# A change to a kernel

A Trainium2 kernel in raw Bass. Each change is traced through the code before it is run; then its result is given, and at the end why.

## The inputs

The reference program's inputs, by name, type and shape:

~~~text
x: float32 [64, 32, 256]
ctx_1024: float32 [64, 257, 256]
mask_Bx1xS2_ik1: int32 [64, 1, 257]
L0_xattn_Wq: float32 [256, 256]
L0_xattn_bq: float32 [256]
L0_xattn_Wk: float32 [256, 256]
L0_xattn_bk: float32 [256]
L0_xattn_Wv: float32 [256, 256]
L0_xattn_bv: float32 [256]
L0_xattn_Wo: float32 [256, 256]
L0_xattn_bo: float32 [256]
L0_xattn_g0: float32 [256]
L0_xattn_beta0: float32 [256]
L0_attn_W_q: float32 [256, 256]
L0_attn_W_k: float32 [256, 256]
L0_attn_W_v: float32 [256, 256]
L0_attn_W_b: float32 [256, 4]
L0_attn_conv_w_q: float32 [256, 4]
L0_attn_conv_w_k: float32 [256, 4]
L0_attn_conv_w_v: float32 [256, 4]
L0_attn_fir_short_w: float32 [4, 64, 3]
L0_attn_fir_long_w: float32 [4, 64, 31]
L0_attn_W_fuse1: float32 [1024, 512]
L0_attn_b_fuse1: float32 [512]
L0_attn_W_fuse2: float32 [512, 16]
L0_attn_b_fuse2: float32 [16]
L0_attn_others_log_tau: float32 [4]
L0_attn_norm_w: float32 [64]
L0_attn_W_o: float32 [256, 256]
L0_ffn_W1: float32 [8, 1024, 256]
L0_ffn_W2: float32 [8, 256, 1024]
L0_ffn_Wr: float32 [8, 256]
L1_xattn_Wq: float32 [256, 256]
L1_xattn_bq: float32 [256]
L1_xattn_Wk: float32 [256, 256]
L1_xattn_bk: float32 [256]
L1_xattn_Wv: float32 [256, 256]
L1_xattn_bv: float32 [256]
L1_xattn_Wo: float32 [256, 256]
L1_xattn_bo: float32 [256]
L1_attn_Wq: float32 [1024, 256]
L1_attn_Wk: float32 [256, 256]
L1_attn_Wv: float32 [256, 256]
L1_attn_Wo: float32 [256, 1024]
L1_attn_q_norm_w: float32 [64]
L1_attn_k_norm_w: float32 [64]
L1_ffn_gate_w: float32 [16, 256]
L1_ffn_bias_e: float32 [16]
L1_ffn_up_w: float32 [16, 128, 256]
L1_ffn_down_w: float32 [16, 256, 128]
L1_ffn_shared_up: float32 [512, 256]
L1_ffn_shared_down: float32 [256, 512]
~~~

## The kernel

This version passes the check below. Parts that the changes do not touch are left out, as marked.

~~~python
from contextlib import ExitStack
import numpy as np
import concourse.bass as bass
from concourse import mybir
F32 = mybir.dt.float32
F32R = mybir.dt.float32r
I32 = mybir.dt.int32
ALU = mybir.AluOpType
ACT = mybir.ActivationFunctionType
AX = mybir.AxisListType
P = 128
B, L, D = 64, 32, 256
DC = D // P
NK = 257
ROWS = B * L
NT = ROWS // P
NP = NT // 2
BT = P // L
NG = ROWS // 512
# ... lines 20 to 27 left out
    def up(self, by=1):
        self.raised += by
        return self.sem, by
    def at(self, n):
        return self.sem, self.held + n
class Layer:
    def __init__(self, K, tag):
        self.K, self.tag, self.ctx, self.sigs = K, tag, ExitStack(), []
# ... lines 36 to 65 left out
def cols(t, width=P):
    return slice(t * width, (t + 1) * width)
# ... lines 68 to 71 left out
def add_bias(e, out, src, bias):
    if e.engine == mybir.EngineType.Activation:
        return e.activation(out, src, ACT.Identity, bias=bias)
    return e.tensor_scalar(out, src, bias, None, ALU.add)
class RowStats:
    def __init__(self, Y, src, eps):
        self.K, self.src, self.eps = Y.K, src, eps
# ... lines 79 to 81 left out
        K = self.K
# ... lines 83 to 95 left out
        K = self.K
        e.wait_ge(*self.var.at(1))
        e.activation(K.std[:, :], K.std[:, :], ACT.Sqrt).then_inc(*self.root.up())
class NormTranspose:
    def __init__(self, Y, xnT=None, parts=None, logits=None, rows=None):
        self.K, self.xnT, self.parts, self.logits, self.rows = Y.K, xnT, parts, logits, rows
# ... lines 102 to 108 left out
    def dve(self, e):
        K = self.K
        for t in range(NT + 4):
# ... lines 112 to 125 left out
            if self.logits and 0 <= u < NT:
                _, n, dst = self.logits
# ... lines 128 to 133 left out
    def pe(self, e):
        K = self.K
        for t in range(NT + 2):
# ... lines 137 to 145 left out
            if self.logits and u >= 0:
                w, n, _ = self.logits
# ... lines 148 to 155 left out
        K = self.K
# ... lines 157 to 164 left out
class FeatureGemm:
    def __init__(self, Y, name, w, inT, finish):
        self.K, self.w, self.inT, self.finish = Y.K, w, inT, finish
        self.mm = Y.sig("pe", name)
        self.ev = [Y.sig(who, f"{name}{m}") for m, (who, _) in enumerate(finish)]
    def pe(self, e):
        for g in range(NG):
# ... lines 172 to 178 left out
    def take(self, e, who):
        for g in range(NG):
# ... lines 181 to 184 left out
    def wait_taken(self, e):
        for s in self.ev:
            e.wait_ge(*s.at(NG))
class OutputRows:
    def __init__(self, Y, name, inT, w, kc):
        self.K, self.inT, self.w, self.kc = Y.K, inT, w, kc
# ... lines 191 to 207 left out
        K.x_loaded = loaded.at(48)
# ... lines 209 to 228 left out
def cross_attention_0(K):
    I = K.ins
    with Layer(K, "a0") as Y:
# ... lines 232 to 292 left out
        with K.nc.Block() as block:
# ... lines 294 to 405 left out
            def _(e):
                for i in range(NP + 1):
# ... lines 408 to 413 left out
                    for t in range(2 * i, 2 * i + 2) if i < NP else ():
# ... lines 415 to 419 left out
                        e.activation(pr[:, s, :], sm[:, s, :], ACT.Exp, bias=neg[:, s:s + 1],
# ... lines 421 to 465 left out
TAPS, SHORT, LONG = 4, 3, 31
FIR_TAPS = [(n, sh) for sh in range(1, LONG) for n in range(4) if sh < (SHORT if n < 2 else LONG)]
def conv_tap(g, n, sh):
    return 18 * g + 6 * (n // 2) + 2 * (sh - 1) + n % 2 + 1
def delta_attention(K):
    I = K.ins
    with Layer(K, "b0") as Y:
# ... lines 473 to 478 left out
        bf1 = sb("bf1", [P, 4])
        f2 = sb("f2", [P, 4, 16])
# ... lines 481 to 491 left out
        with Layer(K, "b0a") as Z:
# ... lines 493 to 496 left out
            T = NormTranspose(Z, xnT, logits=(wb, H0, beta))
# ... lines 498 to 501 left out
            with K.nc.Block() as block:
                @block.sync
                def _(e):
# ... lines 505 to 509 left out
                    e.dma_start(bf1[:, :], I["L0_attn_b_fuse1"]).then_inc(*ld_2.up(16))
                    e.dma_start(f2[:, :, :], features(I["L0_attn_W_fuse2"])).then_inc(*ld_2.up(16))
# ... lines 512 to 516 left out
                def _(e):
# ... lines 518 to 521 left out
                    for g in range(NG):
# ... lines 523 to 528 left out
                            done.then_inc(*t_mm.up())
                    for t in range(NT):
                        s = t % 2
                        e.wait_ge(*a_sq.at(t + 1))
                        if t >= 2:
                            e.wait_ge(*v_n.at(t - 1))
                        for c in range(4):
                            done = e.matmul(K.ps[:, s, 2 * c:2 * c + 2], sq[:, s, c, :], K.headsel, start=True, stop=True)
                        done.then_inc(*t_n.up())
                @block.scalar
                def _(e):
                    N.act(e)
                    T.act(e)
                    e.wait_ge(*T.lg.at(NT))
                    e.activation(beta[:, :, :], beta[:, :, :], ACT.Sigmoid).then_inc(*a_sig.up())
                    e.wait_ge(*ld_1.at(80))
                    for g in range(NG):
                        for n in range(8):
                            if n < 6:
                                j, m = jobs[n]
                                e.wait_ge(*t_mm.at(6 * g + n + 1))
                                e.activation(cv[:, n, :], K.ps[:, n, :], ACT.Copy,
                                             scale=conv[:, j, m, TAPS - 1:TAPS]).then_inc(*a_tap.up())
                            if n >= 2:
                                j, m = jobs[n - 2]
                                dst = (qk[:, m, :], qk[:, 2 + m, :], F[:, m, :])[j]
                                e.wait_ge(*v_tap.at(conv_tap(g, n - 2, TAPS - 1)))
                                e.activation(dst[:, cols(g, 512)], cv[:, n - 2, :], ACT.Silu).then_inc(*a_silu.up())
                    e.wait_ge(*a_silu.at(6 * NG))
                    for t in range(NT):
                        if t >= 2:
                            e.wait_ge(*t_n.at(t - 1))
                        e.activation(sq[:, t % 2, :, :], qk[:, :, cols(t)], ACT.Square).then_inc(*a_sq.up())
                    e.wait_ge(*v_n.at(NT))
                    e.activation(rn[:, :, :], rn[:, :, :], ACT.Sqrt).then_inc(*a_root.up())
                @block.vector
                def _(e):
                    N.dve(e)
                    T.dve(e)
                    for g in range(NG):
                        for pair in (0, 2, 4):
                            for sh in range(1, TAPS):
                                for n in (pair, pair + 1):
                                    j, m = jobs[n]
                                    if sh == 1:
                                        e.wait_ge(*a_tap.at(6 * g + n + 1))
                                    else:
                                        e.wait_ge(*v_tap.at(conv_tap(g, n, sh - 1)))
                                    src = K.ps[:, n, :].rearrange("p (b l) -> p b l", l=L)[:, :, 0:L - sh]
                                    acc = cv[:, n, :].rearrange("p (b l) -> p b l", l=L)[:, :, sh:L]
                                    e.scalar_tensor_tensor(acc, src, conv[:, j, m, TAPS - 1 - sh:TAPS - sh], acc,
                                                           ALU.mult, ALU.add).then_inc(*v_tap.up())
                    for t in range(NT):
                        e.wait_ge(*t_n.at(t + 1))
                        e.tensor_scalar(rn[:, t, :], K.ps[:, t % 2, 0:8], 1e-6, None, ALU.add).then_inc(*v_n.up())
                    e.wait_ge(*a_root.at(1))
                    e.reciprocal(rn[:, :, :], rn[:, :, :]).then_inc(*v_inv.up())
                    e.wait_ge(*v_inv.at(1))
                    e.wait_ge(*a_sig.at(1))
                    e.tensor_tensor(ab[:, :, :], beta[:, :, :], rn[:, :, 4:8], ALU.mult).then_inc(*v_ab.up())
                    e.wait_ge(*v_ab.at(1))
                    e.tensor_tensor(cb[:, :, :], ab[:, :, :], rn[:, :, 4:8], ALU.mult)
        delta_solve(K, xnT, qk, F, fir, dr, rn, cb, ab, f2, bf1, bf2, lg, ld_2)
        mixture_gates(K, lg, gates, ltau)
        delta_mix(K, F, dr, gates, wo, nw)
def delta_solve(K, xnT, qk, F, fir, dr, rn, cb, ab, f2, bf1, bf2, lg, ld_2):
    H2 = NT // 2
    with Layer(K, "b0s") as Y:
        sb = Y.sb
        AS = sb("AS", [P, NT, 2, H0, L])
        A, M = (sb(n, [P, 2, L, L]) for n in "AM")
        step = sb("step", [P, L * L // 4])
        f1 = sb("f1", [P, 8, 512])
        hid0 = sb("hid0", [P, 4, 512])
        ld_f, d_AS, d_Mt = Y.sigs_of("dma", "f1 AS Mt")
        ld_A, d_M = ([Y.sig("dma", f"{n}{h}") for h in range(2)] for n in "AM")
        ld_Mt = [Y.sig("dma", f"Mt{h}") for h in range(2)]
        t_G, t_o, t_oT, t_h, t_lg = Y.sigs_of("pe", "G o oT h lg")
        a_fir, a_oT, a_h = Y.sigs_of("act", "fir oT h")
        v_A, v_S, v_v, v_fir, v_mul, v_M, v_o, v_lg = Y.sigs_of("dve", "A S v fir mul M o lg")
# ... lines 609 to 615 stand in the diff
            return t.unsqueeze(2).to_broadcast([P, H0, n])
        def by_bank(ap):
            return ap.rearrange("p (c b) l -> p c b l", b=2)
        def source(k, g):
            return (xnT[:, k, cols(g, 512)] if k < 2 else F[:, k, cols(g, 512)] if k < 6 else qk[:, k - 6, cols(g, 512)])
        def fir_done(n):
            return n * len(FIR_TAPS)
        pairs = K.pairs.rearrange("t (b i) w h j -> w h (t b) i j", b=BT)
        turned = K.turned.rearrange("n (h m) j i -> n m j h i", h=H0)
        with K.nc.Block() as block:
            @block.sync
            def _(e):
                e.dma_start(f1[:, :, :], features(K.ins["L0_attn_W_fuse1"])).then_inc(*ld_f.up(16))
                for half in range(2):
                    for t in range(H2 * half, H2 * half + H2):
                        e.wait_ge(*v_S.at(t + 1))
                        e.wait_ge(*v_A.at(t + 1))
                        e.dma_start(K.pairs[t], AS[:, t, :, :, :]).then_inc(*d_AS.up(16))
                    e.wait_ge(*d_AS.at(16 * H2 * (half + 1)))
                    for w, dst in enumerate((A, M)):
                        for h in range(H0):
                            e.dma_start(dst[L * h:L * h + L, half, :, :],
                                        pairs[w, h, L * half:L * half + L, :, :]).then_inc(*ld_A[half].up(16))
                for half in range(2):
                    e.wait_ge(*v_M.at((L - 1) * (half + 1)))
                    e.dma_start(K.turned[half], M[:, half, :, :]).then_inc(*d_M[half].up(16))
                    e.wait_ge(*d_M[half].at(16))
                    for t in range(H2):
                        e.dma_start(turned_M(H2 * half + t), turned[half, BT * t:BT * t + BT, :, :, :].rearrange(
                            "m j h i -> (m j) h i")).then_inc(*ld_Mt[half].up(16))
            @block.tensor
            def _(e):
                def grams(t):
                    s = t % 2
                    if t >= 2:
                        e.wait_ge(*v_v.at(t - 1))
                    for h in range(H0):
                        rows = slice(64 * (h % 2), 64 * (h % 2) + 64)
                        for b in range(BT):
                            at = slice(P * t + L * b, P * t + L * b + L)
                            out, col = K.ps[L * b:L * b + L, 2 * s + h % 2, :], L * (h // 2)
                            e.matmul(out[:, col:col + L], qk[rows, 2 + h // 2, at], qk[rows, 2 + h // 2, at],
                                     start=True, stop=True)
                            e.matmul(out[:, P + col:P + col + L], qk[rows, 2 + h // 2, at], qk[rows, h // 2, at],
                                     start=True, stop=True)
                    for c in range(DC):
                        done = e.transpose(K.ps[:, 2 * s, D + c * P:D + (c + 1) * P], F[:, c, cols(t)], K.ident[:, :])
                    done.then_inc(*t_G.up())
                def outputs(t):
                    e.wait_ge(*ld_Mt[t // H2].at(16 * H2))
                    e.wait_ge(*v_v.at(t + 1))
                    if t >= 2:
                        e.wait_ge(*v_o.at(t - 1))
                    for h in range(H0):
                        for b in range(BT):
                            rows = slice(L * b, L * b + L)
                            done = e.matmul(K.ps[rows, 4 + t % 2, DV0 * h:DV0 * h + DV0], turned_M(t)[rows, h, :],
                                            dr[rows, t, DV0 * h:DV0 * h + DV0], start=True, stop=True)
                    done.then_inc(*t_o.up())
                def turn_o(t):
                    e.wait_ge(*v_o.at(t + 1))
                    if t >= 2:
                        e.wait_ge(*a_oT.at(t - 1))
# ... lines 679 to 692 stand in the diff
                    if g >= 2:
# ... lines 694 to 725 stand in the diff
                    e.wait_ge(*t_oT.at(t + 1))
                    e.activation(qk[:, 0:2, cols(t)], K.ps[:, 6 + t % 2, 0:D].rearrange(
                        "p (c n) -> p c n", c=DC), ACT.Copy).then_inc(*a_oT.up())
                def hidden(g):
                    for m in range(4):
# ... lines 731 to 737 stand in the diff
                        e.activation(F[:, dst, cols(half, ROWS // 2)], F[:, src, cols(half, ROWS // 2)], ACT.Copy,
                                     scale=fir[:, src, at - 1:at]).then_inc(*a_fir.up())
# ... lines 740 to 749 stand in the diff
                taps = [0]
                def fir_taps(n):
                    for k in range(taps[0], min(taps[0] + n, 2 * len(FIR_TAPS))):
                        half, j = divmod(k, len(FIR_TAPS))
                        n, sh = FIR_TAPS[j]
                        if sh == 1:
                            e.wait_ge(*a_fir.at(4 * half + n + 1))
                        else:
                            e.wait_ge(*v_fir.at(fir_done(half) + FIR_TAPS.index((n, sh - 1)) + 1))
                        src, dst, at = n % 2, 2 + n, (SHORT, SHORT + LONG)[n // 2]
                        x = F[:, src, cols(half, ROWS // 2)].rearrange("p (b l) -> p b l", l=L)[:, :, 0:L - sh]
                        acc = F[:, dst, cols(half, ROWS // 2)].rearrange("p (b l) -> p b l", l=L)[:, :, sh:L]
                        e.scalar_tensor_tensor(acc, x, fir[:, src, at - 1 - sh:at - sh], acc,
                                               ALU.mult, ALU.add).then_inc(*v_fir.up())
                        taps[0] += 1
                def taken(t):
                    s = t % 2
                    banks = K.ps[:, 2 * s:2 * s + 2, :]
                    e.wait_ge(*t_G.at(t + 1))
                    e.tensor_tensor(by_bank(AS[:, t, 0, :, :]), banks[:, :, 0:2 * L].rearrange("p b (c l) -> p c b l", c=2),
                                    by_bank(by_head(cb[:, t, :], L)), ALU.mult).then_inc(*v_A.up())
                    e.tensor_tensor(by_bank(AS[:, t, 1, :, :]), banks[:, :, P:P + 2 * L].rearrange("p b (c l) -> p c b l", c=2),
                                    by_bank(K.causal.unsqueeze(1).to_broadcast([P, H0, L])), ALU.mult).then_inc(*v_S.up())
                    e.tensor_tensor(heads(dr[:, t, :]), heads(banks[:, 0, D:2 * D]), by_head(ab[:, t, :], DV0), ALU.mult).then_inc(*v_v.up())
                def solve(half, first, last):
                    if first == L - 1:
                        e.wait_ge(*ld_A[half].at(16 * 2 * H0))
                    for i in range(first, last - 1, -1):
                        n = L - i
                        done = (L - 1) * half + L - 1 - i
                        if done:
                            e.wait_ge(*v_M.at(done))
                        part = step[:, 0:i * n].rearrange("p (j r) -> p j r", j=i)
                        e.tensor_tensor(part, M[:, half, i, i:L].unsqueeze(1).to_broadcast([P, i, n]),
                                        A[:, half, i, 0:i].unsqueeze(2).to_broadcast([P, i, n]), ALU.mult).then_inc(*v_mul.up())
                        fir_taps(1)
                        e.wait_ge(*v_mul.at(done + 1))
                        e.tensor_tensor(M[:, half, 0:i, i:L], M[:, half, 0:i, i:L], part, ALU.subtract).then_inc(*v_M.up())
                def outputs(t):
                    e.wait_ge(*t_o.at(t + 1))
                    e.tensor_tensor(heads(dr[:, t, :]), heads(K.ps[:, 4 + t % 2, 0:D]), by_head(rn[:, t, 0:4], DV0),
                                    ALU.mult).then_inc(*v_o.up())
                def logits(g):
                    e.wait_ge(*t_lg.at(g + 1))
                    e.tensor_tensor(lg[:, 4 * g:4 * g + 4, :, :].rearrange("p t h g -> p t (h g)"),
                                    K.ps[:, 4 + g % 2, 256:320].rearrange("p (t g) -> p t g", t=4),
# ... lines 796 to 802 stand in the diff
                for t in range(H2):
                    outputs(t)
                solve(1, 17, 1)
                fir_taps(8)
# ... lines 807 to 813 stand in the diff
def mixture_gates(K, lg, gates, ltau):
    with Layer(K, "b0g") as Y:
        raw, fl, mx, tot = (Y.sb(n, [P, NT, H0]) for n in ("raw", "fl", "mx", "tot"))
        tau = Y.sb("tau", [P, H0])
        oth = Y.sb("oth", [P, NT, H0, 3])
        a_sig, a_tau, a_exp = Y.sigs_of("act", "sig tau exp")
        v_itau, v_scl, v_max, v_sub, v_sum, v_inv, v_floor, v_pval, v_rest, v_scale = Y.sigs_of(
            "dve", "itau scl max sub sum inv floor pval rest scale")
        def over(t):
            return t[:, :, :].unsqueeze(3).to_broadcast([P, NT, H0, 3])
        with K.nc.Block() as block:
            @block.scalar
            def _(e):
                e.activation(tau[:, :], ltau[:, :], ACT.Exp).then_inc(*a_tau.up())
                e.activation(raw[:, :, :], lg[:, :, :, 3], ACT.Sigmoid).then_inc(*a_sig.up())
                e.wait_ge(*v_sub.at(1))
                e.activation(oth[:, :, :, :], oth[:, :, :, :], ACT.Exp).then_inc(*a_exp.up())
            @block.vector
            def _(e):
                e.wait_ge(*a_tau.at(1))
                e.reciprocal(tau[:, :], tau[:, :]).then_inc(*v_itau.up())
                e.wait_ge(*v_itau.at(1))
                e.tensor_tensor(oth[:, :, :, :], lg[:, :, :, 0:3],
                                tau[:, :].unsqueeze(1).unsqueeze(3).to_broadcast([P, NT, H0, 3]), ALU.mult).then_inc(*v_scl.up())
                e.wait_ge(*v_scl.at(1))
                e.tensor_reduce(mx[:, :, :], oth[:, :, :, :], AX.X, ALU.max).then_inc(*v_max.up())
                e.wait_ge(*v_max.at(1))
                e.tensor_tensor(oth[:, :, :, :], oth[:, :, :, :], over(mx), ALU.subtract).then_inc(*v_sub.up())
                e.wait_ge(*a_sig.at(1))
                e.tensor_scalar(fl[:, :, :], raw[:, :, :], 0.09, 0.9, ALU.mult, ALU.add).then_inc(*v_floor.up())
                e.wait_ge(*v_floor.at(1))
                e.tensor_tensor(raw[:, :, :], raw[:, :, :], fl[:, :, :], ALU.mult).then_inc(*v_pval.up())
                e.wait_ge(*v_pval.at(1))
                e.tensor_copy(gates[:, :, :, 3], raw[:, :, :])
                e.tensor_scalar(fl[:, :, :], raw[:, :, :], -1.0, 1.0, ALU.mult, ALU.add).then_inc(*v_rest.up())
                e.wait_ge(*a_exp.at(1))
                e.tensor_reduce(tot[:, :, :], oth[:, :, :, :], AX.X, ALU.add).then_inc(*v_sum.up())
                e.wait_ge(*v_sum.at(1))
                e.reciprocal(tot[:, :, :], tot[:, :, :]).then_inc(*v_inv.up())
                e.wait_ge(*v_inv.at(1))
                e.wait_ge(*v_rest.at(1))
                e.tensor_tensor(tot[:, :, :], tot[:, :, :], fl[:, :, :], ALU.mult).then_inc(*v_scale.up())
                e.wait_ge(*v_scale.at(1))
                e.tensor_tensor(gates[:, :, :, 0:3], oth[:, :, :, :], over(tot), ALU.mult)
def delta_mix(K, F, dr, gates, wo, nw):
    with Layer(K, "b0m") as Y:
        pm = Y.sb("pm", [P, 2, 4, D])
        ss = Y.sb("ss", [P, NT, H0])
        sq = Y.sb("sq", [P, 2, D])
        t_T, t_oT, t_o = Y.sigs_of("pe", "T oT o")
        a_sq, a_root, a_oT = Y.sigs_of("act", "sq root oT")
        v_p, v_a0, v_a1, v_ss, v_eps, v_inv, v_n, v_x = Y.sigs_of("dve", "p a0 a1 ss eps inv n x")
        p_p3 = Y.sig("pool", "p3")
        def by_head(ap):
            return ap.rearrange("p (h v) -> p h v", h=H0)
        def gate(t, g):
            return gates[:, t, :, g].unsqueeze(2).to_broadcast([P, H0, DV0])
        with K.nc.Block() as block:
            @block.tensor
            def _(e):
                for t in range(NT):
                    s = t % 2
                    if t >= 2:
                        e.wait_ge(*v_p.at(3 * (t - 1)))
                    for c in range(6):
                        done = e.transpose(K.ps[:, 2 * s + c // 4, cols(c % 4)], F[:, c, cols(t)], K.ident[:, :])
                    done.then_inc(*t_T.up())
                for t in range(NT + 1):
                    if t < NT:
                        s = t % 2
                        e.wait_ge(*v_n.at(t + 1))
                        if t >= 2:
                            e.wait_ge(*a_oT.at(t - 1))
                        for c in range(DC):
                            done = e.transpose(K.ps[:, 4 + s, cols(c)], K.xnb[:, s, cols(c)], K.ident[:, :])
                        done.then_inc(*t_oT.up())
                    if t:
                        u, s = t - 1, (t - 1) % 2
                        e.wait_ge(*a_oT.at(u + 1))
                        if u >= 2:
# ... lines 894 to 904 left out
            def _(e):
# ... lines 906 to 912 left out
                for t in range(NT):
# ... lines 914 to 917 left out
                    e.activation(K.xs[:, s, :, :], K.ps[:, 4 + s, 0:D].rearrange("p (c n) -> p c n", c=DC),
                                 ACT.Copy, scale=nw[:, 0:1]).then_inc(*a_oT.up())
# ... lines 920 to 954 left out
        self.K, self.rank, self.gt, self.eq, self.p, self.n = K, rank, gt, eq, p, n
# ... lines 956 to 962 left out
        before = self.K.before[:, 0:self.n, 0:self.n].unsqueeze(1).to_broadcast(shape)
# ... lines 964 to 969 left out
def experts_0(K):
    I = K.ins
    E, FC, H = E0, FC0, BLOCK // P
    WIDE = FC0 * D
    with Layer(K, "f0") as Y:
# ... lines 975 to 981 left out
        with Layer(K, "f0r") as Z:
# ... lines 983 to 1000 left out
            T = NormTranspose(Z, rows=xr, logits=(wr, E, rl))
# ... lines 1002 to 1151 left out
        a_xT, a_r, a_h, a_y = Y.sigs_of("act", "xT silu high y")
# ... lines 1153 to 1155 left out
        with K.nc.Block() as block:
# ... lines 1157 to 1216 left out
            def _(e):
# ... lines 1218 to 1226 left out
                def hidden(j):
                    s = j % 2
                    e.wait_ge(*v_xT.at(j + 1))
                    e.wait_ge(*v_w1.at(j + 1))
                    for q in range(4):
                        if j:
                            e.wait_ge(*a_r.at(4 * (j - 1) + q + 1))
                        for n in range(2):
                            for c in range(DC):
                                done = product3(e, K.ps[:, 2 + q, cols(n, BLOCK)], [w[:, s, c, cols(2 * q + n)] for w in w1],
                                                [x[:, s, c, :] for x in xT], c == 0, c == DC - 1)
                        done.then_inc(*t_h.up())
                def outputs(j):
                    s = j % 2
                    e.wait_ge(*v_w2.at(j + 1))
                    e.wait_ge(*v_l.at(4 * j + 4))
                    if j >= 2:
                        e.wait_ge(*a_y.at(j - 1))
                    for n in range(H):
                        for f in range(FC):
                            done = product3(e, K.ps[:, 6 + s, cols(n, D)], [x[:, s, f, cols(n)] for x in h],
                                            [w[:, s, f, :] for w in w2], f == 0, f == FC - 1)
                    done.then_inc(*t_y.up())
                turn(0)
                for j in range(BLOCKS + 1):
                    if j + 1 < BLOCKS:
                        turn(j + 1)
                    if j < BLOCKS:
                        hidden(j)
                    if j:
                        outputs(j - 1)
            @block.scalar
            def _(e):
# ... lines 1260 to 1264 left out
                def high(j, q):
# ... lines 1266 to 1268 left out
                    e.activation(h[0][:, j % 2, 2 * q:2 * q + 2, :], hr[:, q, :, :], ACT.Copy).then_inc(*a_h.up())
# ... lines 1270 to 1289 left out
            def _(e):
# ... lines 1291 to 1302 left out
                for j in range(BLOCKS):
                    if j + 1 < BLOCKS:
                        turned(j + 1)
                    for q in range(4):
                        e.wait_ge(*a_h.at(4 * j + q + 1))
# ... lines 1308 to 1319 left out
def cross_attention_1(K):
    I = K.ins
    HG, NE = 4, NK + 1
    with Layer(K, "a1") as Y:
# ... lines 1324 to 1386 left out
        with K.nc.Block() as block:
# ... lines 1388 to 1412 left out
            def _(e):
# ... lines 1414 to 1431 left out
                def outputs(b):
                    e.wait_ge(*v_M.at(b + 1))
                    for g in range(HG):
                        half = slice(64 * (g % 2), 64 * (g % 2) + 64)
                        done = e.matmul(K.ps[half, 7, L * (g // 2):L * (g // 2) + L], mo[:, b % 2, g, :], K.eye, start=True, stop=True)
                    done.then_inc(*t_O.up())
# ... lines 1438 to 1469 left out
                for b in range(B + 2):
# ... lines 1471 to 1473 left out
                    if b >= 2:
                        outputs(b - 2)
# ... lines 1476 to 1483 left out
            def _(e):
# ... lines 1485 to 1490 left out
                for b in range(B + 2):
                    if b < B:
# ... lines 1493 to 1495 left out
                        for c in range(DC):
                            e.activation(kT[:, b % 2, c, :], K.ps[:, 4 + c, 0:NK], ACT.Identity,
                                         bias=bk[:, c:c + 1]).then_inc(*a_K.up())
                    if b >= 2:
                        u = b - 2
                        e.wait_ge(*t_O.at(u + 1))
                        for c in range(DC):
                            done = e.activation(qT[:, c, cols(u, L)], K.ps[:, 7, cols(c, L)], ACT.Identity, bias=bv[:, c:c + 1])
# ... lines 1504 to 1512 left out
                    if b < B:
# ... lines 1514 to 1518 left out
                        for g in range(HG):
                            e.activation(pr[:, b % 2, g, :], K.ps[:, g, 0:NK], ACT.Exp, bias=neg[:, b % 2, g:g + 1],
# ... lines 1521 to 1589 left out
def self_attention(K):
    I = K.ins
    HQ, HT, W = 16, 20, 64
    with Layer(K, "s") as Y:
# ... lines 1594 to 1601 left out
        with Layer(K, "sq") as Z:
# ... lines 1603 to 1613 left out
            half = [slice(0, 32), slice(32, 64)]
            def banks(s):
                return K.ps[:, 3 * s:3 * s + 3, :].rearrange("p b n -> p (b n)")[:, 0:HT * W].rearrange("p (h n) -> p h n", n=W)
            with K.nc.Block() as block:
# ... lines 1618 to 1684 left out
                def _(e):
# ... lines 1686 to 1688 left out
                    for n, (lo, hi) in enumerate(((0, HQ), (HQ, HT))):
# ... lines 1690 to 1692 left out
                        for a, b in (half, half[::-1]):
# ... lines 1694 to 1697 left out
                    for t in range(NT + 1):
                        if t < NT:
# ... lines 1700 to 1704 left out
                            for a, b in (half, half[::-1]):
# ... lines 1706 to 1852 left out
def experts_1(K):
    I = K.ins
    E, G, EA = 16, 4, 20
    with Layer(K, "g") as Y:
        sb = Y.sb
        wr = sb("wr", [P, DC, E])
        bias = sb("bias", [P, E])
# ... lines 1860 to 1869 left out
        with Layer(K, "gr") as Z:
            gt, eq = (Z.sb(n, [P, NT * E * E]) for n in ("gt", "eq"))
            N = RowStats(Z, K.x, 1e-5)
            T = NormTranspose(Z, parts=(xnH, xnL), logits=(wr, E, s_))
# ... lines 1874 to 1879 left out
            with K.nc.Block() as block:
                @block.sync
                def _(e):
                    e.dma_start(wr[:, :, :], features(I["L1_ffn_gate_wT"])).then_inc(*ld_r.up(16))
                    e.dma_start(bias[:, :], I["L1_ffn_bias_e"].partition_broadcast(P)).then_inc(*ld_r.up(16))
# ... lines 1885 to 1898 left out
                def _(e):
# ... lines 1900 to 1903 left out
                    e.tensor_tensor(sc[:, :, :], s_[:, :, :], bias[:, :].unsqueeze(1).to_broadcast([P, NT, E]), ALU.add).then_inc(*v_sc.up())
# ... lines 1905 to 1936 left out
        a_r, a_s, a_h = Y.sigs_of("act", "relu square high")
        v_l, v_y = Y.sigs_of("dve", "low y")
        jobs = [(x, g) for x in range(EA) for g in range(NG)]
        with K.nc.Block() as block:
# ... lines 1941 to 1950 left out
            def _(e):
                for x in range(EA):
                    s = x % 2
                    e.wait_ge(*ld_w[s].at(32 * (x // 2 + 1)))
                    if x >= 2:
                        e.wait_ge(*t_y.at(2 * NG * (x - 1)))
# ... lines 1957 to 1960 left out
            def _(e):
                def hidden(n):
                    x, g = jobs[n]
                    e.wait_ge(*p_w.at(x + 1))
                    if n >= 4:
                        e.wait_ge(*a_r.at(n - 3))
                    for c in range(DC):
                        done = product3(e, K.ps[:, n % 4, :], [w[:, x % 2, cols(c)] for w in w1],
                                        [t[:, c, cols(g, 512)] for t in (xnH, xnL)], c == 0, c == DC - 1)
                    done.then_inc(*t_h.up())
                def outputs(n):
                    x, g = jobs[n]
                    e.wait_ge(*v_l.at(n + 1))
                    for half in range(2):
                        bank = 4 + 2 * (n % 2) + half
                        if n >= 2:
                            e.wait_ge(*v_y.at(2 * n + half - 3))
                        for t in range(2):
                            done = product3(e, K.ps[:, bank, cols(t, D)], [q[:, n % 4, cols(2 * half + t)] for q in h],
                                            [w[:, x % 2, D:2 * D] for w in w1], True, True)
                        done.then_inc(*t_y.up())
                for n in range(len(jobs) + 2):
                    if n < len(jobs):
                        hidden(n)
                    if n >= 2:
                        outputs(n - 2)
            @block.scalar
            def _(e):
                for n in range(len(jobs)):
# ... lines 1990 to 1998 left out
                    e.activation(h[0][:, n % 4, :], hr[:, n % 2, :], ACT.Copy).then_inc(*a_h.up())
            @block.vector
            def _(e):
                for n in range(len(jobs) + 2):
                    if n < len(jobs):
                        e.wait_ge(*a_h.at(n + 1))
                        e.tensor_tensor(h[1][:, n % 4, :], hr[:, n % 2, :], h[0][:, n % 4, :].bitcast(F32), ALU.subtract).then_inc(*v_l.up())
                    if n >= 2:
                        m = n - 2
                        x, g = jobs[m]
                        for half in range(2):
                            e.wait_ge(*t_y.at(2 * m + half + 1))
                            for t in range(2):
                                row = 4 * g + 2 * half + t
                                done = e.scalar_tensor_tensor(K.x[:, row, :], K.ps[:, 4 + 2 * (m % 2) + half, cols(t, D)],
# ... lines 2014 to 2018 left out
        K = Kern(nc, ctx, ins, out)
        K.x = K.sb("x", [P, NT, D])
        K.xnb = K.sb("xnb", [P, 2, D])
        K.xs = K.sb("xs", [P, 4, DC, P])
        K.bn = K.sb("bn", [P, NT, 6])
        K.mv = K.sb("mv", [P, NT, 2])
        K.std = K.sb("std", [P, NT])
        K.rstd = K.sb("rstd", [P, NT])
        K.ident = K.sb("ident", [P, P])
        K.masks = K.sb("masks", [P, MASK_COLS])
        K.before = K.sb("before", [P, 16, 16])
        K.pairs = nc.dram_tensor("pairs", (NT, P, 2, H0, L), F32, kind="Internal").ap()
        K.turned = nc.dram_tensor("turned", (2, P, L, L), F32, kind="Internal").ap()
        K.rows = nc.dram_tensor("rows", (ROWS, D), F32, kind="Internal").ap()
        K.outs = nc.dram_tensor("outs", (BLOCKS * BLOCK, D), F32, kind="Internal").ap()
        at = MASK_AT
        K.eye, K.causal, K.headsel = (K.masks[:, at[n][0]:at[n][1]] for n in ("eye", "causal", "headsel"))
        K.under, K.ones, K.steps, K.turns, K.lane, K.lanes, K.chunks = (
            K.masks[:, at[n][0]:at[n][1]] for n in ("under", "ones", "steps", "turns", "lane", "lanes", "chunks"))
        K.head16, K.diag16 = (K.masks[:, at[n][0]:at[n][1]] for n in ("head16", "diag16"))
        K.ps = ctx.enter_context(nc.psum_tensor("ps", [P, 8, 512], F32))
# ... lines 2040 to 2061 left out
    at, n = {}, 0
    for k, v in parts.items():
        at[k] = (n, n + v.shape[1])
# ... lines 2065 to 2113 left out
    up = np.concatenate([a["L1_ffn_up_w"], a["L1_ffn_shared_up"].reshape(4, P, D)], axis=0)
# ... lines 2115 to 2132 left out
~~~

## The check

Each version is built for the chip and then run in the instruction-level simulator with its race detector on. The run must end, and the outputs must be finite and agree with the reference within bounds. A version can fail by a data race, a semaphore race, a deadlock, NaN or inf, wrong values, a read of memory that it has not written, or a refusal by the build. The simulator fills memory that was never written with NaN and refuses most reads of bytes that still belong to an earlier tile. The race detector takes semaphore waits and drains, with what follows from them, as order. Queue order serves between TensorE's matmuls and transposes, except in the row-tile case below; on another engine it does not order a compute instruction's write after an earlier compute instruction's read, whatever the distance. It also counts as data races, when nothing orders them, two engines on one PSUM bank and 32-partition quadrant, reads included; two matmuls from different row tiles of one tiling mode into one bank and quadrant; and two Pool instructions in which different Q7 cores both read or both write the same 16 partitions, the cores being counted from each operand's start partition. A wait on an engine's compute instruction covers its earlier compute instructions. Most reads of SBUF or PSUM bytes last written under another tensor's name are refused, padding included.

## Change 1, to the kernel above

~~~diff
--- before.py
+++ after.py
@@ -609,7 +609,9 @@
         def turned_M(t):
             return AS[:, t, 1, :, :]
         def hid(g, m):
-            return A[:, m // 2, 16 * (m % 2):16 * (m % 2) + 16, :].rearrange("p i j -> p (i j)") if g % 2 else hid0[:, m, :]
+            if g % 2:
+                return AS[:, 4 * m:4 * m + 4, 0, :, :].rearrange("p t h l -> p t (h l)")
+            return hid0[:, m, :].rearrange("p (t n) -> p t n", t=4)
         def heads(ap):
             return ap.rearrange("p (h l) -> p h l", h=H0)
         def by_head(t, n):
@@ -679,14 +681,18 @@
                     for c in range(DC):
                         done = e.transpose(K.ps[:, 6 + t % 2, cols(c)], dr[:, t, cols(c)], K.ident[:, :])
                     done.then_inc(*t_oT.up())
-                def fuse(g):
+                def fuse_most(g):
                     e.wait_ge(*v_fir.at(fir_done(g // 2 + 1)))
-                    e.wait_ge(*a_oT.at(4 * g + 4))
                     for m in range(4):
                         if g:
                             e.wait_ge(*a_h.at(4 * g + m - 3))
-                        for k in range(8):
-                            done = e.matmul(K.ps[:, m, :], f1[:, k, cols(m)], source(k, g), start=(k == 0), stop=(k == 7))
+                        for k in range(6):
+                            e.matmul(K.ps[:, m, :], f1[:, k, cols(m)], source(k, g), start=(k == 0), stop=False)
+                def fuse_rest(g):
+                    e.wait_ge(*a_oT.at(4 * g + 4))
+                    for m in range(4):
+                        for k in range(6, 8):
+                            done = e.matmul(K.ps[:, m, :], f1[:, k, cols(m)], source(k, g), start=False, stop=(k == 7))
                         done.then_inc(*t_h.up())
                 def logits(g):
                     e.wait_ge(*a_h.at(4 * g + 4))
@@ -694,32 +700,30 @@
                         e.wait_ge(*v_lg.at(g - 1))
                     for t in range(4):
                         for k in range(4):
-                            done = e.matmul(K.ps[:, 4 + g % 2, 256 + 16 * t:256 + 16 * t + 16], hid(g, k)[:, cols(t)], f2[:, k, :],
+                            done = e.matmul(K.ps[:, 4 + g % 2, 256 + 16 * t:256 + 16 * t + 16], hid(g, k)[:, t, :], f2[:, k, :],
                                             start=(k == 0), stop=(k == 3))
                     done.then_inc(*t_lg.up())
+                def half_outputs(half):
+                    for t in range(H2 * half, H2 * half + H2 + 1):
+                        if t < H2 * half + H2:
+                            outputs(t)
+                        if t > H2 * half:
+                            turn_o(t - 1)
                 for t in range(NT):
                     grams(t)
-                for t in range(H2 + 1):
-                    if t < H2:
-                        outputs(t)
-                    if t:
-                        turn_o(t - 1)
+                e.wait_ge(*v_v.at(NT))
                 e.wait_ge(*ld_f.at(16))
+                fuse_most(0)
+                half_outputs(0)
+                fuse_rest(0)
                 e.wait_ge(*ld_2.at(96))
-                e.wait_ge(*v_v.at(NT))
-                fuse(0)
-                for t in range(H2, NT + 1):
-                    if t < NT:
-                        outputs(t)
-                    if t > H2:
-                        turn_o(t - 1)
-                fuse(1)
-                logits(0)
-                fuse(2)
-                logits(1)
-                fuse(3)
-                logits(2)
-                logits(3)
+                for g in range(1, NG):
+                    fuse_most(g)
+                    if g == 2:
+                        half_outputs(1)
+                    fuse_rest(g)
+                    logits(g - 1)
+                logits(NG - 1)
             @block.scalar
             def _(e):
                 def turned_o(t):
@@ -731,7 +735,7 @@
                         e.wait_ge(*t_h.at(4 * g + m + 1))
                         if g >= 2:
                             e.wait_ge(*t_lg.at(g - 1))
-                        e.activation(hid(g, m), K.ps[:, m, :], ACT.Gelu, bias=bf1[:, m:m + 1]).then_inc(*a_h.up())
+                        e.activation(hid(g, m), K.ps[:, m, :].rearrange("p (t n) -> p t n", t=4), ACT.Gelu, bias=bf1[:, m:m + 1]).then_inc(*a_h.up())
                 for half in range(2):
                     for n in range(4):
                         src, dst, at = n % 2, 2 + n, (SHORT, SHORT + LONG)[n // 2]
@@ -740,10 +744,10 @@
                 e.wait_ge(*ld_2.at(96))
                 for t in range(H2):
                     turned_o(t)
-                hidden(0)
-                for t in range(H2, NT):
-                    turned_o(t)
-                for g in range(1, NG):
+                for g in range(NG):
+                    if g == 2:
+                        for t in range(H2, NT):
+                            turned_o(t)
                     hidden(g)
             @block.vector
             def _(e):
@@ -796,7 +800,7 @@
                                     bf2[:, :].unsqueeze(1).to_broadcast([P, 4, 16]), ALU.add).then_inc(*v_lg.up())
                 for t in range(NT):
                     taken(t)
-                    fir_taps(2)
+                    fir_taps(2 if t < H2 else 3)
                 solve(0, L - 1, 1)
                 fir_taps(1)
                 solve(1, L - 1, 18)
@@ -807,7 +811,7 @@
                 for t in range(H2, NT):
                     outputs(t)
                     fir_taps(2)
-                fir_taps(len(FIR_TAPS))
+                fir_taps(2 * len(FIR_TAPS))
                 e.wait_ge(*ld_2.at(96))
                 for g in range(NG):
                     logits(g)
~~~

### Trace

1. Hunks in order.
 - `hid`: odd g now maps to `AS[:, 4m:4m+4, 0]` viewed [P, 4, 128]. Even g stays in `hid0`, viewed [P, 4, 128].
 - PE `fuse` is split. `fuse_most` does k 0..5 into banks 0..3 and waits on `v_fir` and `a_h`. `fuse_rest` does k 6..7, waits on `a_oT` and raises `t_h`.
 - PE `logits` indexes `hid(g, k)[:, t, :]`.
 - PE main order is new: `half_outputs(0)` and `half_outputs(1)`, with the waits on `v_v`, `ld_f` and `ld_2` moved.
 - Scalar `hidden` reads its PSUM bank viewed in three dimensions.
 - Scalar order: `turned_o(8..15)` now sits between `hidden(1)` and `hidden(2)`.
 - Vector: three taps per `taken` for t >= 8, and a final `fir_taps(2 * len(FIR_TAPS))`.

2. Constants. NT = 16, H2 = 8, NG = 4, H0 = 4, L = 32. `FIR_TAPS` has n 0,1 for sh 1,2 (4 entries) and n 2,3 for sh 1..30 (60 entries), so 64 in all. `fir_done(1)` = 64 and `fir_done(2)` = 128. `fir_taps` stops at k = 128 and raises `v_fir` by one per tap.

3. Are the new operands of `hid` legal? `AS[:, 4m:4m+4, 0, :, :]` is [P, 4, 4, 32]. Its (h l) is contiguous, which gives [P, 4, 128]. `K.ps[:, m, :]` viewed with t=4 is [P, 4, 128] inside one bank. For `logits`, `[:, t, :]` is [P, 128], matching the former `cols(t)`. Shapes agree.

4. Does Scalar write AS slot 0 too early in `hidden(1)`? Its other users are `taken` (write) and the sync DMAs to `K.pairs`. Sync passes `e.wait_ge(*d_AS.at(16 * H2 * (half + 1)))` for both halves before it issues any `ld_Mt` DMA. PE `outputs(0)` waits for `ld_Mt[0]` at 128, and `t_h` of g = 1 comes later. Scalar waits on that `t_h`, so the write is ordered. `turned_M` lives in slot 1, which is disjoint. `hidden(3)` rewrites the region only after `t_lg.at(2)`.

5. Does the open accumulation in banks 0..3 survive `half_outputs`? `outputs` writes banks 4 and 5, and `turn_o` writes 6 and 7. The Trainium skill's page "PSUM — Partial Sum Buffer" says a first matmul clears bits only over its own bank and written quadrants. Banks 0..3 keep their bits, so `start=False` at k = 6 adds. Each of the four m groups has its own bank.

6. Banks 0..3 against other engines. `e.wait_ge(*v_v.at(NT))` now precedes `fuse_most(0)`, so the reads in `taken` are over. For g >= 1, bank m waits for `a_h` at 4g+m-3: g = 1, m = 0 gives 1; g = 3, m = 3 gives 12, the last reader of bank 3. Ordered.

7. Banks 4 and 5. `logits(0)` writes bank 4 after `half_outputs(0)`, whose last `turn_o(7)` waits for `v_o` 8. `outputs(8..15)` writes columns 0:256 and leaves the finished data of `logits(0)` in 256:320, since only bits are cleared. Vector reads it after its `outputs(15)`, and `logits(2)` waits for `v_lg` 1. No collision shows here.

8. First trip for progress. PE: grams, `v_v` 16, `ld_f` 16, then `fuse_most(0)` waiting for `v_fir` 64. Vector taps: t 0..7 gives 16, t 8..15 gives 24 more, total 40. `solve(0, 31, 1)` has 31 steps and reaches 71, passing 64 at step 24. It needs `ld_A[0]` from sync, which hangs on `v_A`, `v_S` and its own `d_AS` only. PE is released. `outputs(0)` then needs `ld_Mt[0]`, which follows `v_M` 31. Vector goes on to `fir_taps(1)` = 72 and `solve(1, 31, 18)`, 14 steps, = 86, then serves `outputs(0..7)`. Scalar runs `turned_o(0..7)`. `fuse_rest(0)` waits for `a_oT` 4. This part proceeds.

9. Trip g = 1. `fuse_most(1)` waits for `v_fir` at fir_done(0 + 1) = 64, already met, and for `a_h` 1..4 from `hidden(0)`. `fuse_rest(1)` waits for `a_oT` 8, met. `logits(0)` waits for `a_h` 4, and its `f2` is covered by `ld_2` 96. Scalar `hidden(1)` brings `a_h` to 8, then Scalar enters `turned_o(8)` and waits for `t_oT` 9.

10. Trip g = 2. `fuse_most(2)` begins with `e.wait_ge(*v_fir.at(fir_done(g // 2 + 1)))`, which is `v_fir` 128. The call stands before `half_outputs(1)`. How many taps has Vector done by then? After `outputs(0..7)` at 86 come `solve(1, 17, 1)`, 17 steps, = 103, and `fir_taps(8)`, = 111. The next Vector instruction is the wait in `outputs(8)`: `e.wait_ge(*t_o.at(t + 1))`, i.e. `t_o` 9.

11. Who raises `t_o` to 9? Only PE `outputs(8)`, inside `half_outputs(1)`, behind `fuse_most(2)` in PE program order. PE waits for `v_fir` 128 and Vector stands at 111. The missing 17 taps lie after Vector's `outputs(8)`: 16 from `fir_taps(2)` in that loop, and one from the final call. Does anything else raise `v_fir`? Only `fir_taps` on Vector does. The count in step 8 is rechecked: 16 + 24 + 31 + 1 + 14 + 17 + 8 = 111. The two extra sets of taps are eight in all and do not close the gap. The cycle is closed: PE waits for Vector, Vector waits for PE, and Scalar waits on `t_oT` 9 behind PE.

12. Was the former order free of this? It placed outputs 8..15 before `fuse(2)`, so `v_fir` 128 could be reached. The move of `fuse_most(2)` ahead of `half_outputs(1)` makes the cycle.

13. Remaining places. The final `fir_taps(128)` is capped at 128 and never runs out of range. Vector's waits inside the taps refer to earlier taps and to `a_fir` up to 8, which Scalar raises at the start of the block. Reads of F[:, 2..5] by `fuse_most(0)` and `fuse_most(1)` are covered by `v_fir` 64 for half 0. Sync finishes `ld_Mt[1]` once `v_M` is 62, which Vector reaches before stopping.

14. Weighing. No race, bad operand or unwritten read shows up before the stop. The mutual wait at g = 2 holds on every schedule, as it rests on fixed counts, 111 against 128. The forecast is that the run stops with PE at `v_fir` 128 and Vector at `t_o` 9.

Verdict before the run: it deadlocks (chance of passing: 2 in 100).

### Result

The version deadlocked.

~~~text
DeadlockException: Deadlock detected!
simulate(): machine quiescent with 25 timeline(s) still parked — deadlock:
  core 0 I-3633: parked on SemWait { wait: SyncWait { sync_type: semaphore, id: 135, ant_name: Some("dve_a0_34_inv"), wait_mode: sem_ge_imm, wait_value: Some(144), wait_reg: None }, receive_overhead_ns: 12 }
  core 0 I-3989: parked on SemWait { wait: SyncWait { sync_type: semaphore, id: 143, ant_name: Some("pe_a0_42_pv"), wait_mode: sem_ge_imm, wait_value: Some(25), wait_reg: None }, receive_overhead_ns: 8 }
  core 0 I-4582: parked on SemWait { wait: SyncWait { sync_type: semaphore, id: 142, ant_name: Some("pe_a0_41_prT"), wait_mode: sem_ge_imm, wait_value: Some(25), wait_reg: None }, receive_overhead_ns: 7 }
[cut]
~~~

## Trying a fix

Step 11 found it. Likely, a0's semaphores are reused with 16 held: `inv` 144 is `v_fir` 128, `prT` 25 is `t_o` 9, `pv` 25 is `t_oT` 9. The message is cut. Vector must finish its taps before `outputs(8)`; this keeps `fuse_most(2)` early.

~~~diff
--- before.py
+++ after.py
@@ -808,5 +808,5 @@
                     outputs(t)
                 solve(1, 17, 1)
-                fir_taps(8)
+                fir_taps(2 * len(FIR_TAPS))
                 for t in range(H2, NT):
                     outputs(t)
~~~

Vector now goes from 103 to 128 taps before it waits for `t_o` 9, needing only earlier taps and `a_fir`. PE then passes `fuse_most(2)` and reaches `outputs(8)`; later `fir_taps` calls do nothing. Scalar's `turned_o(8)` follows, and `logits(2)` needs only `v_lg` 1. The remaining risk is a race hidden by the stop, in bank 4 or in the reused `AS`; the waits appear to cover both. Chance of passing: 91 in 100.

The patched version passed the check.

The run confirms that the stop is gone and that no second fault in this block fails the check; the patched version was not run on a chip. The patch cures the fault. It gives up the taps interleaved with `outputs(8..15)` and leaves idle `fir_taps` calls. By the counts, placing `half_outputs(1)` before `fuse_most(2)` would also break the cycle, at the price of part of the change; that version was not run. The forecast's "needs only `v_lg` 1" is false: `logits(2)` also waits for `a_h` 12. The semaphore reuse is a guess at left-out lines, marked likely.

## Why change 1 failed

The rule comes from the code: each engine meets its waits in program order, so no wait may need an increment that stands, directly or through other engines, behind a wait that only later instructions of the blocked engine can satisfy. Before the change, `outputs(8..15)` stood ahead of `fuse(2)` on PE, so Vector could finish its taps. A chip would hang too; the Trainium skill's page "Debugging Trainium Hangs" names an unsatisfiable set of semaphore waits as a cause.

The trace in hindsight. Steps 10 and 11 decided it, and the counts 111 and 128 hold when recounted. The eight extra taps that step 11 mentions all come from the calls after `taken(8)` to `taken(15)` and are already in the 111. The first run settles the stop itself. That steps 4 to 7 found no race is supported by the patched version, which keeps those PE and Scalar lines and passes; on a chip they are not run. No second fault was named, and none showed. No deciding step rested on left-out lines.

To carry over. When a wait is moved ahead of a block that another engine needs, total the increments that the other engine makes before its first wait on that block, and compare the sum with the awaited count. Where the need runs through a third engine, follow its waits in the same way.
